# A change to a kernel

A Trainium2 kernel in raw Bass. Each change is traced through the code before it is run; then its result is given, and at the end why.

## The inputs

From the reference program:

~~~python
kernel_name = 'mk_gnn_resnorm_d2_gnn_r32_786f76'
~~~

The reference program's inputs, by name, type and shape:

~~~text
x: float32 [3125, 160]
src: int32 [103125]
dst: int32 [103125]
edge_attr_10: float32 [103125, 10]
edge_attr_4: float32 [103125, 4]
edge_attr_64: float32 [103125, 64]
node_vec1: float32 [3125, 1]
node_vec1_n2: float32 [3125, 1]
node_vec1_n3: float32 [3125, 1]
L0_gnn_lin1_ws: float32 [64, 64]
L0_gnn_lin1_wv: float32 [32, 32]
L0_gnn_fc_w1: float32 [64, 64]
L0_gnn_fc_w2: float32 [64, 224]
L0_gnn_sc_ws: float32 [64, 96]
L0_gnn_sc_wv: float32 [32, 32]
L0_gnn_lin2_ws: float32 [96, 96]
L0_gnn_lin2_wv: float32 [128, 32]
L1_gnn_Ws_sc_a: float32 [64, 64]
L1_gnn_Wv_sc_a: float32 [32, 32]
L1_gnn_Ws_sc_c: float32 [64, 64]
L1_gnn_Wv_sc_c: float32 [32, 32]
L1_gnn_Ws_l1_a: float32 [64, 64]
L1_gnn_Wv_l1_a: float32 [32, 32]
L1_gnn_Ws_l1_c: float32 [64, 64]
L1_gnn_Wv_l1_c: float32 [32, 32]
L1_gnn_W_fc1: float32 [10, 100]
L1_gnn_W_fc2: float32 [100, 192]
L1_gnn_Ws_l2_a: float32 [96, 96]
L1_gnn_Wv_l2_a: float32 [96, 96]
L1_gnn_Ws_l2_c: float32 [96, 96]
L1_gnn_Wv_l2_c: float32 [96, 96]
L1_gnn_Ws_l3: float32 [96, 64]
L1_gnn_Wv_l3: float32 [96, 32]
~~~

## The kernel

This version passes the check below. Parts that the changes do not touch are left out, as marked.

~~~python
import math
from contextlib import ExitStack
import concourse.bass as bass
from concourse import mybir
from concourse.alu_op_type import AluOpType as ALU
F32 = mybir.dt.float32
I32 = mybir.dt.int32
ACT = mybir.ActivationFunctionType
AX = mybir.AxisListType
P = 128
TILE = 128
GROUP = 2 * TILE
Q = 4
ITER = Q * GROUP
PAIR = TILE
BLOCK = 4 * TILE
WIN = 32
SUB = 8
NB = 5
S, V = 64, 32
D = S + 3 * V
EPS = 1e-5
INV_SQRT = lambda d: 1.0 / float(d) ** 0.5
class Layer:
    def __init__(self, vector_products, chunks):
        self.k = vector_products
        self.wn = 2 * S + V * self.k
        self.pn = 2 * S + 3 * V * self.k
        self.chunks = chunks
        self.units = sum(len(range(4)[c[2]]) for c in chunks)
R0A, R0B, R0C, R0D = 0, 3 * 96, 3 * 96 + 3 * 192, 4 * 96 + 3 * 192
R0_COLS = R0D + 96
R1S, R1V, R1W = 0, 4 * 128, 4 * 128 + 192
# ... lines 34 to 48 left out
def cross_parts():
    parts = []
    for k in range(3):
        a, b = R0A + 96 * k, R0B + 192 * k + 96
        for j, i, sign in (((k + 1) % 3, (k + 2) % 3, 1), ((k + 2) % 3, (k + 1) % 3, -1)):
            row, col = ((64, a), (96, a), (0, b))[i]
# ... lines 55 to 69 left out
def gnn_kernel(nc, ins, out, n_nodes, n_edges):
# ... lines 71 to 75 left out
    n_pad = n_steps * NB * P
    n_win = -(-n_nodes // SUB)
    n_rows = n_pad // P
    last_q = min(Q, max(2, -(-(n_edges - (n_iter - 1) * ITER) // GROUP)))
    node_at = node_iterations(n_nodes, n_edges, n_iter, n_rows)
    early = len(node_at)
    n_late = n_rows - early
    ahead_blocks = n_pairs - 3
    ahead = int(n_late > 0 and BLOCK * ahead_blocks >= -(-(early + 1) * P * n_edges // n_nodes) + BLOCK)
# ... lines 85 to 88 left out
    L0 = Layer(3, [(S, P, slice(1, 4), 0), (S + P, P, slice(1, 4), 3), (S + 2 * P, 96, slice(0, 1), 6),
                   (0, S, slice(0, 1), 7)])
    L1 = Layer(2, [(S, P, slice(1, 4), 0), (S + P, P, slice(0, 4, 3), 3), (0, S, slice(0, 1), 5)])
    U0, U1 = L0.units, L1.units
    with ExitStack() as ctx:
# ... lines 94 to 97 left out
        acc = sb("acc", [P, n_pad * U0])
# ... lines 99 to 103 left out
        iota = sb("iota", [P, WIN])
        window = sb("window", [P, SUB])
        ident = sb("ident", [P, P])
# ... lines 107 to 112 left out
        self0, lin1s, lin1v, r0 = (w[name] for name in ("self0", "lin1s", "lin1v", "r0"))
        l2t, l3 = w["l2t"][0:96], w["l3"][0:96]
        front = WEIGHTS["lin0"]
        r1 = sb("r1", [P, R1_COLS])
# ... lines 117 to 119 left out
        prod = sb("prod", [P, Q, 2, L0.pn])
        rows = sb("rows", [P, Q, 2, D])
        hot = sb("hot", [P, 2, 4, SUB])
        whot = sb("whot", [P, 2, 4, SUB, 4])
        sel = sb("sel", [P, 2, WIN, 4])
        part = sb("part", [P, 2, L0.pn])
        place = w["place"].rearrange("p (n a) -> p n a", a=4)
        xs_all = sb("xs", [P, n_pad])
        xv_all = sb("xv", [P, n_pad])
        xs = xs_all[0:S].rearrange("p (j n) -> p j n", j=n_steps)
        xv = xv_all[0:96].rearrange("p (j n) -> p j n", j=n_steps)
        comp = sb("comp", [96, 192])[:]
        h_out = sb("h_out", [P, 2, NB, D])
        flat_prod = prod[:].rearrange("p q h c -> p (q h c)")
        flat_rows = rows[:].rearrange("p q h c -> p (q h c)")
        flat_h = h_out[:].rearrange("p s t c -> p (s t c)")
        gate_in = flat_prod[:, 0:max(early, 1) * 96].rearrange("p (t c) -> p t c", c=96)
        assert early * 96 <= Q * 2 * L0.pn
        def tile_of(t, layer):
            return acc[:, t * layer.units * P:(t + 1) * layer.units * P]
# ... lines 140 to 157 stand in the diff
        base_s = [xs_all[:, t * P:t * P + S] for t in range(n_rows)]
        base_v = [xv_all[:, t * P:t * P + 96] for t in range(n_rows)]
        result = [tile_of(t, L1)[:, 0:D] for t in range(n_rows)]
        coef = sb("coef", [P, n_steps, 3, NB])
        am = sb("am", [P, n_steps, 2, NB])
        moments = sb("moments", [P, 6])
        stat = sb("stat", [P, n_rows + 1, 2])
        std = sb("std", [P, 2, n_rows + 1])
        stat2 = sb("stat2", [P, n_rows, 2])
        std2 = sb("std2", [P, 3, n_rows])
        zero = sb("zero", [P, 1])
        tiny = sb("tiny", [P, 1])
        eps = sb("eps", [P, 1])
# ... lines 171 to 174 left out
        pre_ps = bank[AGG_BANK[0]][:, WIN * U0:WIN * U0 + 192]
        h0_slots = [h_out[:, s] for s in range(2)]
        n0_ps = [ps[:, 512 * b:512 * b + NB * 256].rearrange("p (t c) -> p t c", t=NB)[:, :, 0:D] for b in (0, 3)]
# ... lines 178 to 180 left out
        loop_x = (bank[2][:, ride:ride + S], bank[2][:, ride + S:ride + D])
        loop_turned = (bank[6][:, ride:ride + P], bank[7][0:96, ride:ride + 2 * P])
        loop_lin = (bank[6][:, ride:ride + 2 * S], bank[7][:, ride:ride + 192])
        h_dram = [nc.dram_tensor(f"h{l}_rows", [(l + 1) * n_pad, D], F32).ap() for l in range(2)]
# ... lines 185 to 206 left out
        table_asked = sem("table_asked")
# ... lines 208 to 213 left out
        cells_cleared = sem("cells_cleared")
        n1_tile = sem("n1_tile")
        n1_xrow = sem("n1_xrow")
# ... lines 217 to 221 left out
        n1_std = sem("n1_std")
        n1_x1 = sem("n1_x1")
        n1_turned = sem("n1_turned")
        n1_copied = sem("n1_copied")
        n1_copied_act = sem("n1_copied_act")
        n1_lin = sem("n1_lin")
        n1_out = sem("n1_out")
        n1_out_act = sem("n1_out_act")
        n1_base = sem("n1_base")
        n1_stored = [sem(f"n1_stored{p}") for p in range(2)]
        late_stored = sem("late_stored")
# ... lines 233 to 243 left out
        n2_var = sem("n2_var")
# ... lines 245 to 249 left out
        n2_out_late = sem("n2_out_late")
        n2_stored = sem("n2_stored")
# ... lines 252 to 305 left out
        for k in range(3):
            for m in range(2):
                col = R1V + 96 * m + V * k
# ... lines 309 to 335 left out
        assert half <= 512 and n_tiles <= ITER and o + 4 <= Q * 2 * L0.pn and n_tiles <= Q * 2 * D
# ... lines 337 to 340 left out
        scaled = [
            (self0[0:S, 0:96], INV_SQRT(S)), (self0[0:96, 96:192], INV_SQRT(V)),
            (r0[:, 0:R0B], c0 * INV_SQRT(128)),
            (r0[:, R0B:R0C].rearrange("p (k m c) -> p k m c", k=3, m=2)[:, :, 0], c0 * INV_SQRT(96) * INV_SQRT(3)),
            (r0[:, R0B:R0C].rearrange("p (k m c) -> p k m c", k=3, m=2)[:, :, 1], c0 * INV_SQRT(128)),
            (r0[:, R0C:R0D], c0 * INV_SQRT(128)), (r0[:, R0D:R0D + 96], c0 * INV_SQRT(96)),
# ... lines 347 to 349 left out
        def at(ap, j):
            if isinstance(j, int):
                return ap[j]
            ap = ap[bass.ds(j, 1)]
            return ap.rearrange("o p c -> (o p) c" if len(ap.shape) == 3 else "o p t c -> (o p) t c")
        def step_rows(dram):
            return dram.rearrange("(j t p) c -> j p t c", t=NB, p=P)
        def row_scale(table, t, m):
            return table[:, t // NB, m, t % NB:t % NB + 1]
        class Link:
            def __init__(self, eng, s, start):
                self.eng, self.s, self.start, self.n = eng, s, start, 0
            def __call__(self, ins_):
                self.n += 1
                ins_.then_inc(self.s, 1)
                self.eng.wait_ge(self.s, self.start + self.n)
        class Edge:
            def __init__(self, n):
                self.loaded = sem(f"e{n}_loaded")
                self.mixed = sem(f"e{n}_mixed")
                self.hidden = sem(f"e{n}_hidden")
                self.weights = sem(f"e{n}_weights")
                self.index = [sem(f"e{n}_index{p}") for p in range(2)]
                self.rows = [sem(f"e{n}_rows{q}") for q in range(Q)]
                self.hot = sem(f"e{n}_hot")
                self.whot = sem(f"e{n}_whot")
                self.prod = sem(f"e{n}_prod")
                self.sel = sem(f"e{n}_sel")
                self.zsum = sem(f"e{n}_zsum")
                self.gsum = sem(f"e{n}_gsum")
                self.part = sem(f"e{n}_part")
                self.gpart = sem(f"e{n}_gpart")
                self.agg = sem(f"e{n}_agg")
                self.added = sem(f"e{n}_added")
                self.window = sem(f"e{n}_window")
        edge = [Edge(0), Edge(1)]
        edge_feats = [ins["edge64"], ins["edge10"]]
        def edge_loads(sp, l, part):
# ... lines 388 to 397 left out
            def body(i, par):
                hold(sp, e.mixed, i)
                features(i)
                for q in range(Q):
                    hold(sp, e.rows[q], 32 * i)
                nodes(i + 1, par)
            def store1(t):
                hold(sp, n1_out, t + 1)
                sp.dma_start(h_dram[1][t * P:t * P + P], loop_cell(t).h).then_inc(n1_stored[t % 2], 16)
# ... lines 407 to 427 left out
        def edge_gathers(pool, l):
            e = edge[l]
            def body(i, par):
                hold(pool, e.index[par], 8 * i + 16 - 8 * par)
                for q in groups(i):
                    hold(pool, e.prod, i * Q + q - Q + 1)
                    for h in range(2):
                        pool.indirect_dma_start(
                            out=rows[:, q, h], out_offset=None, in_=h_dram[l][0:n_pad],
                            in_offset=bass.IndirectOffsetOnAxis(ap=idx[:, par, 2 * q + h:2 * q + h + 1], axis=0),
                        ).then_inc(e.rows[q], 16)
            looped2(pool, n_iter, body)
        def edge_silu(act, l, layer):
            e = edge[l]
            wide = P if l == 0 else GROUP
            scale = INV_SQRT(64) if l == 0 else 1.0
            def silu(i, q):
# ... lines 445 to 447 left out
            def evict(b, slot):
                act.wait_ge(e.zsum, b + 1)
                wait(act, e.agg, b - 1)
                act.activation(part[:, slot, 0:layer.pn], bank[4 + slot][:, 0:layer.pn], ACT.Copy).then_inc(e.part, 1)
            def body(i):
# ... lines 453 to 460 left out
                if l == 0 and nodes_at(i, 0) is not None:
                    gate(nodes_at(i, 0), loop_cell(0))
                if l == 0 and nodes_at(i, 1) is not None:
                    root(nodes_at(i, 1), n_rows)
            def gate(t, c):
                act.wait_ge(n1_scaled, t + 1)
# ... lines 467 to 473 stand in the diff
            if l == 0:
                for i in range(n_iter - 1):
                    body(i)
            else:
# ... lines 478 to 485 stand in the diff
            act.wait_ge(g_scaled, 1)
            if early:
                act.activation(gate_in, gate_in, ACT.Sigmoid).then_inc(g_gates, 1)
            for t in range(early, n_rows):
                gate(t, own_cell(t))
            for t in range(early, n_rows):
                root(t, t)
# ... lines 493 to 501 stand in the diff
        def late_in(k):
            b = bank[(0, 6)[k % 2]]
            return b[:, 0:192], (b[:, 192:192 + S], b[:, 192 + S:192 + D])
        def late_turned(k):
            s, v = bank[(7, 2)[k % 2]], bank[(3, 1)[k % 2]]
            return s[:, 0:P], v[0:96, 0:2 * P].rearrange("p (m n) -> p m n", m=2)
        def late_lin(k):
            return bank[(4, 5)[k % 2]][:, 0:2 * D]
        def weights_of(l, q):
            b = 2 + 4 * (q % 2)
            if l == 1:
                return ps[:, 512 * b:512 * b + 2 * L1.wn].rearrange("p (h c) -> p h c", h=2)
# ... lines 514 to 516 left out
        def edge_tensor(pe, l, layer, general):
            e = edge[l]
            loads = 16 if l == 0 else 32
            agg = bank[AGG_BANK[l]][:, 0:WIN * layer.units].rearrange("p (n u) -> p n u", u=layer.units)
# ... lines 521 to 529 left out
            def radial(i, q, riding=True):
                pe.wait_ge(e.hidden, i * Q + q + 1)
                wait(pe, e.prod, i * Q + q - 1)
                if l == 0 and not general and riding:
# ... lines 534 to 538 left out
                    if q == 3 and nodes_at(i, 2) is not None:
                        turn(pe, nodes_at(i, 2), loop_cell(0), *loop_turned)
                    if q == 1 and nodes_at(i, 3) is not None:
                        t = nodes_at(i, 3)
                        pe.wait_ge(n1_copied, t + 1)
                        linear(pe, t, loop_cell(0), *loop_lin)
# ... lines 545 to 547 left out
                for h in range(2):
                    if l == 0:
                        r = slice(64 * h, 64 * h + 64)
                        mm = pe.matmul(w[:, h, 0:layer.wn], hidden[r, q * P:(q + 1) * P], w2_0[r], start=True,
                                       stop=True)
                    else:
                        c = (2 * q + h) * P
                        mm = pe.matmul(w[:, h, 0:layer.wn], hidden[:, c:c + P], w2_1[:], start=True, stop=True)
                mm.then_inc(e.weights, 1)
            def tile_sums(slot, summed):
                for t in range(4):
                    mm = pe.matmul(bank[4 + slot][SUB * 4 * t:SUB * 4 * (t + 1), 0:layer.pn],
                                   whot[:, slot, t].rearrange("p n a -> p (n a)"),
                                   prod[:, 2 * slot + t // 2, t % 2, 0:layer.pn], start=True, stop=True)
                mm.then_inc(summed, 1)
            def placed(slot):
                for m, (c, size, attrs, u) in enumerate(layer.chunks):
                    count = len(range(4)[attrs])
                    mm = pe.matmul(agg[0:size, :, u:u + count], part[:, slot, c:c + size], sel[:, slot, :, attrs],
                                   start=(m == 0), stop=(m == len(layer.chunks) - 1), skip_group_check=True)
                mm.then_inc(e.agg, 1)
# ... lines 569 to 618 left out
            if general:
                if l == 0 and early:
                    pe.sem_inc(n1_turned, early)
# ... lines 622 to 646 left out
            if l == 1:
                for t in range(left, n_rows):
# ... lines 649 to 651 left out
            if general:
# ... lines 653 to 656 left out
            for t in range(left, n_rows):
                k = t - early
                if general and k == 0 and early:
# ... lines 660 to 662 left out
            for t in range(early, n_rows):
                k, c = t - early, own_cell(t)
                if k >= 2:
                    pe.wait_ge(n1_copied, t - 1)
                    pe.wait_ge(n1_copied_act, k - 1)
                turn(pe, t, c, *late_turned(k))
                pe.wait_ge(n1_copied, t + 1)
                pe.wait_ge(n1_copied_act, k + 1)
                if k >= 2:
                    pe.wait_ge(n1_out_act, k - 1)
                    pe.wait_ge(n1_base, t - 1)
                o = late_lin(k).rearrange("p (m c) -> p m c", m=2)
                linear(pe, t, c, o[:, :, 0:S], o[:, :, S:D])
            if general:
                for t in range(early):
                    k, c = n_rows + t, own_cell(t)
                    wait(pe, n1_copied, k)
                    pe.wait_ge(n1_copied_act, n_late)
                    turn(pe, k, c, *late_turned(0))
                    pe.wait_ge(n1_copied, k + 1)
                    wait(pe, n1_base, k)
                    pe.wait_ge(n1_out_act, n_late)
# ... lines 685 to 742 stand in the diff
                dve.memset(acc[:, a:b], 0.0).then_inc(acc_freed, 1)
        def gated(dve, c, y):
            dve.tensor_tensor(y[:, 0:S], c.pre[:, 0:S], c.gates[:, 0:S], ALU.mult)
            return dve.tensor_tensor(
                y[:, S:D].rearrange("p (i c) -> p i c", i=3), c.pre[:, 96:192].rearrange("p (i c) -> p i c", i=3),
                spread(c.gates[:, S:96], 1, 3), ALU.mult)
# ... lines 749 to 762 stand in the diff
                ins_ = dve.tensor_scalar(c.zz_v[m], c.y[:, S:D], a[m], None, ALU.mult)
# ... lines 764 to 776 stand in the diff
            dve.scalar_tensor_tensor(out=r[:, 0:S], in0=o[:, 1, 0:S], scalar=row_scale(am, t, 1), in1=y[:, 0:S],
                                     op0=ALU.mult, op1=ALU.add)
            dve.scalar_tensor_tensor(out=r[:, S:D].rearrange("p (c i) -> p i c", i=3),
                                     in0=o[:, 1, S:D].rearrange("p (i c) -> p i c", i=3),
                                     scalar=row_scale(am, t, 1),
# ... lines 782 to 789 stand in the diff
            def weighted_hot(w, slot, hot_slot, count, nodes):
                r = rel[:, w] if isinstance(w, int) else rel[:, bass.ds(w, 1)].rearrange("p o t -> p (o t)")
                dve.tensor_tensor(hot[:, hot_slot], spread(nodes, 1, 4), spread(r, 2, SUB),
                                  ALU.is_equal).then_inc(e.hot, 1)
                dve.wait_ge(e.hot, count + 1)
                a = attr[:, 4 * w:4 * w + 4] if isinstance(w, int) else attr[:, bass.ds(w * 4, 4)]
                dve.tensor_tensor(whot[:, slot], spread(hot[:, hot_slot], 3, 4), spread(a, 2, SUB),
                                  ALU.mult).then_inc(e.whot, 1)
# ... lines 798 to 800 left out
            def products(i, q):
                dve.wait_ge(e.rows[q], 32 * i + 32)
                dve.wait_ge(e.weights, i * Q + q + 1)
                w = weights_of(l, q)
                dve.tensor_tensor(prod[:, q, :, 0:2 * S].rearrange("p h (k c) -> p h k c", k=2),
                                  w[:, :, 0:2 * S].rearrange("p h (k c) -> p h k c", k=2),
                                  spread(rows[:, q, :, 0:S], 2, 2), ALU.mult)
                for h in range(2):
                    ins_ = dve.tensor_tensor(
                        prod[:, q, h, 2 * S:layer.pn].rearrange("p (k i c) -> p k i c", k=layer.k, i=3),
                        spread(w[:, h, 2 * S:layer.wn].rearrange("p (k c) -> p k c", k=layer.k), 2, 3),
                        spread(rows[:, q, h, S:D].rearrange("p (i c) -> p i c", i=3), 1, layer.k), ALU.mult)
                ins_.then_inc(e.prod, 1)
            def add(w):
                s = first[0:1, w:w + 1] if isinstance(w, int) else first[0:1, bass.ds(w, 1)]
                offset = dve.value_load(s, min_val=0, max_val=n_nodes - 1) * U
                dve.wait_ge(e.agg, w + 1)
                wait(dve, e.added, w)
                a = acc[:, bass.ds(offset, WIN * U)]
                dve.tensor_tensor(a, a, bank[AGG_BANK[l]][:, 0:WIN * U], ALU.add).then_inc(e.added, 1)
            def every_window(w, slot):
# ... lines 822 to 826 left out
                dve.tensor_tensor(acc[:, 0:WIN * U], acc[:, 0:WIN * U], bank[AGG_BANK[l]][:, 0:WIN * U],
                                  ALU.add).then_inc(e.added, 1)
                dve.wait_ge(e.added, w * n_win + 1)
                dve.tensor_scalar(window[:], window[:], float(SUB), None, ALU.add).then_inc(e.window, 1)
                hold(dve, e.window, w * (n_win + 1) + 2)
                with dve.Fori(1, n_win) as v:
# ... lines 833 to 838 left out
                    dve.tensor_tensor(a, a, bank[AGG_BANK[l]][:, 0:WIN * U], ALU.add).then_inc(e.added, 1)
                    dve.wait_ge(e.added, count + 1)
                    dve.tensor_scalar(window[:], window[:], float(SUB), None, ALU.add).then_inc(e.window, 1)
                    dve.wait_ge(e.window, w * (n_win + 1) + v + 2)
            link = Link(dve, n2_chain, 0)
            step = Link(dve, n1_chain, 0)
            def body(i, node=None):
                for slot in range(2):
# ... lines 847 to 859 left out
                    if l == 0 and slot == 0 and nodes_at(i, 1) is not None:
# ... lines 861 to 864 left out
                        variance(dve, cell, n_rows, step).then_inc(n1_var, 1)
                    if l == 0 and slot == 0 and nodes_at(i, 2) is not None:
                        t = nodes_at(i, 2)
                        dve.wait_ge(n1_std, t + 1)
# ... lines 869 to 879 left out
                    if l == 0 and slot == 1 and nodes_at(i, 2) is not None:
                        t = nodes_at(i, 2)
                        dve.wait_ge(n1_turned, t + 1)
                        dve.tensor_copy(cell.ts, loop_turned[0])
                        dve.tensor_copy(cell.tv, loop_turned[1].rearrange("p (m n) -> p m n", m=2)).then_inc(
                            n1_copied, 1)
                    if l == 0 and slot == 0 and nodes_at(i, 3) is not None:
# ... lines 887 to 890 left out
                        h = loop_cell(t).h
                        dve.tensor_copy(h[:, 0:S], s[:, 0:S])
                        dve.tensor_copy(h[:, S:D], v[:, 0:96]).then_inc(n1_out, 1)
                if node is not None and l == 1:
                    node_rows(dve, node, bank[7][:, 0:2 * D], link)
            cell = loop_cell(0)
            left = 0
            if general:
                if l == 0 and early:
                    for signal in (n1_scaled, n1_var, n1_out, n1_x1, n1_copied, n1_base, n1_summed):
# ... lines 901 to 904 left out
            else:
# ... lines 906 to 916 left out
                if ahead and l == 0:
                    scaled_in(dve, early, late_in(0)[0], own_cell(early), n1_xrow).then_inc(n1_scaled, 1)
                add(n_pairs - 2)
                if ahead and l == 1:
                    node_rows(dve, early, late_sums(early), link)
# ... lines 922 to 932 stand in the diff
                deviation2(dve, 1)
                return
            dve.wait_ge(comp_placed, 16 * len(comp_parts))
            late = list(range(early, n_rows))
            def scale_late(t):
                scaled_in(dve, t, late_in(t - early)[0], own_cell(t), n1_xrow).then_inc(n1_scaled, 1)
            if general:
                for t in range(early):
                    c = own_cell(t)
                    scaled_in(dve, t, late_in(0)[0], c, n1_xrow)
                    dve.tensor_scalar(c.gates, late_in(0)[0][:, 0:96], row_scale(coef, t, 0), None, ALU.mult)
                    dve.wait_ge(n1_xrow, t + 1)
                    for m, r in enumerate((slice(0, S), slice(S, D))):
# ... lines 946 to 949 left out
            for t in late[(0 if general else ahead):2]:
                scale_late(t)
            for k, t in enumerate(late):
                c = own_cell(t)
                dve.wait_ge(n1_gates, t + 1)
                x_added(dve, t, c, late_in(k)[1], step)
                dve.sem_inc(n1_summed, 1)
                variance(dve, c, t, step).then_inc(n1_var, 1)
                if k + 2 < len(late):
                    scale_late(t + 2)
            for t in late:
                dve.wait_ge(n1_std, t + 1)
                normed(dve, t, own_cell(t), t, step)
# ... lines 963 to 969 stand in the diff
                for t in late:
                    if t * U0 * P < n_pad * U1:
                        dve.wait_ge(n1_base, n_rows)
                        dve.wait_ge(late_stored, 16 * n_late)
                        free(dve, t)
                return
# ... lines 976 to 982 stand in the diff
            dve.sem_inc(g_var, 1)
            if early:
                dve.wait_ge(g_std, 1)
            for t in range(early):
                normed(dve, t, own_cell(t), t, step)
            for p in range(2):
                wait(dve, n1_stored[p], 16 * ((early + 1 - p) // 2))
            for t in range(early):
                n, c, o = n_rows + t, own_cell(t), late_lin(0)
                dve.wait_ge(n1_turned, n + 1)
                dve.tensor_copy(c.ts, late_turned(0)[0])
                dve.tensor_copy(c.tv, late_turned(0)[1]).then_inc(n1_copied, 1)
                based(dve, n, t, c, o[:, D:D + S], o[:, D + S:2 * D]).then_inc(n1_base, 1)
                wait(dve, g_stored[t % 2], 16 * (t // 2))
                dve.tensor_copy(loop_cell(t).h, o[:, 0:D]).then_inc(g_out, 1)
            dve.wait_ge(late_stored, 16 * n_late)
            dve.wait_ge(n1_lin, n_rows + early)
            for t in range(n_rows):
                free(dve, t)
        halves = [range(0, early), range(early, n_rows)]
# ... lines 1003 to 1007 left out
        def deviation2(dve, m):
            if m >= len(halves):
                return
            r = slice(halves[m].start, halves[m].stop)
            dve.wait_ge(n2_std, m + 1)
            dve.reciprocal(std2[:, 1, r], std2[:, 0, r]).then_inc(n2_norm, 1)
            dve.wait_ge(n2_norm, 2 * m + 1)
            dve.scalar_tensor_tensor(out=std2[:, 2, r], in0=stat2[:, r, 0], scalar=-1.0, in1=std2[:, 1, r],
# ... lines 1016 to 1023 stand in the diff
                                  ALU.mult).then_inc(n2_out_dve, 1)
        @block.sync
        def _(sp):
            sp.dma_start(first_i, ins["first"]).then_inc(first_landed, 16)
            sp.dma_start(weights[:, 0:front], ins["weights"][:, 0:front]).then_inc(front_landed, 16)
            sp.dma_start(coef[:], ins["coef"]).then_inc(coef_landed, 16)
            def load0(j):
                sp.dma_start(xs[:, j], ins["xs"][j]).then_inc(n0_in[j], 16)
                sp.dma_start(xv[:, j], ins["xv"][j]).then_inc(n0_in[j], 16)
# ... lines 1033 to 1037 left out
            sp.dma_start(ident[:], ins["ident"]).then_inc(tables_landed, 16)
            for j in range(n_steps):
                hold(sp, n0_out, j + 1)
                sp.dma_start(step_rows(h_dram[0])[j], h0_slots[j % 2]).then_inc(n0_stored[j % 2], 16)
# ... lines 1042 to 1048 left out
            for q in range(Q):
                hold(sp, edge[0].rows[q], 32 * (n_iter if q < last_q else n_iter - 1))
            edge_loads(sp, 1, 0)
            hold(sp, near_ready, 1)
            aside = sp.value_load(flag[0:1, 1:2], min_val=0, max_val=1) * n_pad
            for p in range(2):
                hold(sp, n1_stored[p], 16 * ((early + 1 - p) // 2))
            for t in range(early):
                hold(sp, g_out, t + 1)
# ... lines 1058 to 1064 stand in the diff
                s = acc[:, a * U1 * P:(a + k) * U1 * P].rearrange("p (t c) -> p t c", t=k)[:, :, 0:D]
                d = out[a * P:(a + k) * P].rearrange("(t p) c -> p t c", p=P)
                sp.dma_start(d, s).then_inc(n2_stored, 16)
            stores = 0
            for tiles, done in ((by_dve, n2_out_dve), (by_act, n2_out_act), (by_pool, n2_out_pool)):
                for a in range(tiles.start, tiles.stop, 5):
                    b = min(a + 5, tiles.stop)
                    hold(sp, done, b - tiles.start)
                    store2(range(a, b))
# ... lines 1074 to 1080 stand in the diff
        def _(pool):
            edges = [2 * i - 2 for i in node_at] + [ahead_blocks] * ahead
            pool.memset(bound, 0.0).then_inc(bound_ready, 1)
            pool.wait_ge(bound_ready, 1)
            for t, w in enumerate(edges):
# ... lines 1086 to 1093 left out
            wait(pool, late_stored, 16 * n_late)
            edge_gathers(pool, 1)
            if early:
                pool.wait_ge(n2_norm, 2)
                for t in by_pool:
                    pool.tensor_scalar(result[t], result[t], stat2[:, t, 0:1], std2[:, 1, t:t + 1], ALU.subtract,
                                       ALU.mult).then_inc(n2_out_pool, 1)
        @block.scalar
        def _(act):
            act.wait_ge(zero_ready, 1)
            for t in range(n_rows):
                act.activation(tile_of(t, L0), zero[:].to_broadcast([P, U0 * P]), ACT.Copy).then_inc(acc_zeroed, 1)
# ... lines 1106 to 1108 left out
            edge_silu(act, 0, L0)
            edge_silu(act, 1, L1)
            for m, r in enumerate(halves):
                act.wait_ge(n2_var, r.stop)
                act.activation(std2[:, 0, r.start:r.stop], stat2[:, r.start:r.stop, 1], ACT.Sqrt,
                               bias=eps[:]).then_inc(n2_std, 1)
                if r.stop == early:
                    act.wait_ge(n2_norm, 2)
                    for t in by_act:
                        act.activation(result[t], result[t], ACT.Identity, bias=std2[:, 2, t:t + 1],
                                       scale=std2[:, 1, t:t + 1]).then_inc(n2_out_act, 1)
# ... lines 1120 to 1127 left out
        def _(pe):
# ... lines 1129 to 1133 left out
            for j in range(n_steps):
                pe.wait_ge(n0_in[j], 32)
                wait(pe, n0_out, j - 1)
                for t in range(NB):
                    x = slice(t * P, t * P + P)
                    pe.matmul(n0_ps[j % 2][:, t, 0:S], xs[:, j, x], lin0[0:S, 0:S], start=True, stop=True)
                    mm = pe.matmul(n0_ps[j % 2][:, t, S:D], xv[:, j, x], lin0[0:96, 96:192], start=True, stop=True)
                mm.then_inc(n0_mm, 1)
            pe.wait_ge(weights_landed, 16)
            pe.wait_ge(far_found, 1)
            for m, (a, b, c) in enumerate(((0, S, 0), (0, S, 64), (S, 96, 128), (S, 96, 160))):
                mm = pe.matmul(comp_ps[:, c:c + b - a], l2t[:, 96 * m:96 * m + 96], l3[:, a:b], start=True,
                               stop=True)
            mm.then_inc(comp_ready, 1)
            pe.wait_ge(tables_landed, 32)
            pe.matmul(far_turn_ps, far_max, ident[:], start=True, stop=True).then_inc(far_turned, 1)
# ... lines 1150 to 1156 left out
        def _(dve):
            dve.memset(r1[:], 0.0).then_inc(r1_cleared, 1)
            dve.memset(zero[:], 0.0).then_inc(zero_ready, 1)
            dve.memset(eps[:], EPS).then_inc(setup_step, 1)
            dve.memset(ones, 1.0).then_inc(first_cast, 1)
            link = Link(dve, setup_step, 1)
# ... lines 1163 to 1166 left out
            dve.tensor_scalar(lin0[0:S, 0:S], lin0[0:S, 0:S], INV_SQRT(S), None, ALU.mult).then_inc(front_scaled, 1)
            dve.tensor_scalar(lin0[0:96, 96:192], lin0[0:96, 96:192], INV_SQRT(V), None,
                              ALU.mult).then_inc(front_scaled, 1)
# ... lines 1170 to 1189 left out
            link(dve.tensor_tensor(far_shift, far_shift, far_shift, ALU.mult))
            link(dve.tensor_reduce(far_pair[:, 1:2], far_shift, AX.X, ALU.max))
            dve.tensor_reduce(far_max, far_pair, AX.X, ALU.max).then_inc(far_found, 1)
            dve.wait_ge(bound_ready, early + ahead + 1)
            link(dve.tensor_tensor(late, bound, first_f.rearrange("o (w t) -> o w t", t=4)[:, :, 0], ALU.subtract))
            link(dve.tensor_reduce(late_max, late, AX.X, ALU.max))
            link(dve.tensor_scalar(flag_late, late_max, 0.0, None, ALU.is_gt))
            for j in range(n_steps):
                dve.wait_ge(n0_mm, j + 1)
                wait(dve, n0_stored[j % 2], 16 * (j // 2))
                dve.tensor_tensor(h0_slots[j % 2], n0_ps[j % 2], spread(coef[:, j, 0], 2, D),
                                  ALU.mult).then_inc(n0_out, 1)
            dve.wait_ge(far_turned, 1)
            link(dve.tensor_reduce(far_row, far_turn_ps, AX.X, ALU.max))
            link(dve.tensor_scalar(flag_far, far_row, 1.0, None, ALU.is_gt))
            link(dve.tensor_tensor(flag_f, flag_far, flag_late, ALU.max))
            link(dve.tensor_scalar(flag_near, flag_f, -1.0, 1.0, ALU.mult, ALU.add))
# ... lines 1207 to 1209 left out
            link(dve.tensor_copy(flag_all, flag_ps))
            link(dve.tensor_tensor(far, dst_f, rel_flat, ALU.subtract))
            link(dve.scalar_tensor_tensor(out=rel_flat, in0=far, scalar=flag_all, in1=rel_flat, op0=ALU.mult,
                                          op1=ALU.add))
            link(dve.tensor_scalar(far_shift, shift[:], flag_all, None, ALU.mult))
            link(dve.tensor_tensor(shift[:], shift[:], far_shift, ALU.subtract))
            dve.wait_ge(comp_ready, 1)
            g = c1 * C_X
            dve.tensor_scalar(comp[0:64, :], comp_ps[0:64], g, None, ALU.mult).then_inc(comp_scaled, 1)
            dve.tensor_scalar(comp[64:96, 0:128], comp_ps[64:96, 0:128], g * INV_SQRT(3), None,
                              ALU.mult).then_inc(comp_scaled, 1)
            dve.tensor_scalar(comp[64:96, 128:192], comp_ps[64:96, 128:192], g, None,
                              ALU.mult).then_inc(comp_scaled, 1)
            dve.memset(bank[AGG_BANK[0]], 0.0).then_inc(banks_cleared, 1)
            dve.wait_ge(weights_landed, 16)
            for tile, factor in scaled:
                dve.tensor_scalar(tile, tile, factor, None, ALU.mult).then_inc(weights_scaled, 1)
            dve.wait_ge(weights_scaled, len(scaled))
            for tile, factor in signed:
                dve.tensor_scalar(tile, tile, factor, None, ALU.mult).then_inc(weights_scaled, 1)
            dve.wait_ge(acc_zeroed, n_rows)
            for p in range(2):
# ... lines 1232 to 1238 stand in the diff
            wait(dve, acc_freed, len([t for t in range(n_rows) if t * U0 * P < n_pad * U1]))
            dve.wait_ge(n1_copied_act, n_late)
            dve.wait_ge(n1_out_act, n_late)
            dve.wait_ge(g_gates, int(early > 0))
            dve.memset(bank[AGG_BANK[1]], 0.0).then_inc(banks_cleared, 1)
            branched(dve, edge_vector, 1, L1)
def placed_weights(given):
    import numpy as np
    tiles = {name: np.zeros((P, cols), np.float32) for name, cols in WEIGHTS.items()}
    def put(name, row, col, block):
        tiles[name][row:row + block.shape[0], col:col + block.shape[1]] = block
    g0 = {name[len("L0_gnn_"):]: np.asarray(a) for name, a in given.items() if name.startswith("L0_gnn_")}
    g1 = {name[len("L1_gnn_"):]: np.asarray(a) for name, a in given.items() if name.startswith("L1_gnn_")}
    for h in range(2):
        put("w1_0", S * h, S * h, g0["fc_w1"])
        put("w1_1", 32 * h, 0, g1["W_fc1"])
        for col, a, b in ((0, 0, 128), (128, 192, 224), (160, 160, 192), (192, 128, 160)):
            put("w2_0", S * h, col, g0["fc_w2"][:, a:b])
    for col, a, b in ((0, 0, 128), (128, 160, 192), (160, 128, 160)):
        put("w2_1", 0, col, g1["W_fc2"][:, a:b])
    put("lin0", 0, 0, g0["lin1_ws"])
    put("self0", 0, 0, g0["sc_ws"])
    for i in range(3):
        put("lin0", V * i, 96 + V * i, g0["lin1_wv"])
        put("self0", V * i, 96 + V * i, g0["sc_wv"])
    for m, part in enumerate(("l1_a", "sc_a", "l1_c", "sc_c")):
        put("lin1s", S * (m // 2), S * (m % 2), g1[f"Ws_{part}"])
        for i in range(3):
            put("lin1v", V * i, 96 * m + V * i, g1[f"Wv_{part}"])
    lin2s, lin2v = g0["lin2_ws"], g0["lin2_wv"]
    put("r0", 0, R0D, lin2s[0:64])
    for k in range(3):
        put("r0", 0, R0A + 96 * k + V * k, lin2v[0:64])
        put("r0", V + V * k, R0B + 192 * k, lin2s[64:96])
        put("r0", V * k, R0C + V * k, lin2v[64:96])
    for row, col, _ in cross_parts():
        put("r0", row, col, lin2v[96:128])
    for m, part in enumerate(("Ws_l2_a", "Ws_l2_c", "Wv_l2_a", "Wv_l2_c")):
# ... lines 1277 to 1279 left out
    row, node, part = np.arange(P)[:, None, None], np.arange(WIN)[None, :, None], np.arange(4)
    put("place", 0, 0, np.where(row % 4 == part, node - row // 4 % SUB, -2 * WIN).reshape(P, 4 * WIN))
    return np.concatenate(list(tiles.values()), 1)
def kernel(x, src, dst, edge_attr_10, edge_attr_4, edge_attr_64, node_vec1, node_vec1_n2, node_vec1_n3, **weights):
# ... lines 1284 to 1291 left out
    n_pad = n_steps * NB * P
# ... lines 1293 to 1300 left out
    coef = np.concatenate([pad(a, n_pad) for a in (node_vec1, node_vec1_n2, node_vec1_n3)], 1)
# ... lines 1302 to 1324 left out
~~~

## The check

Each version is built for the chip and then run in the instruction-level simulator with its race detector on. The run must end, and the outputs must be finite and agree with the reference within bounds. A version can fail by a data race, a semaphore race, a deadlock, NaN or inf, wrong values, a read of memory that it has not written, or a refusal by the build. The simulator fills memory that was never written with NaN and refuses most reads of bytes that still belong to an earlier tile.

## Change 1, to the kernel above

~~~diff
--- before.py
+++ after.py
@@ -140,18 +140,21 @@
         def unit(layer, t, u):
             return tile_of(t, layer).rearrange("p (n u) -> p n u", u=layer.units)[:, :, u]
         class Cell:
-            def __init__(self, a, gates, tv, h):
-                self.pre, self.gates = a[:, 0:192], gates
-                self.y = a[:, 288:448]
-                zz = a[:, 448:768]
-                self.zz = zz.rearrange("p (m c) -> p m c", m=2)
+            def __init__(self, a, gates, tv, h, m=P):
+                self.m = m
+                self.pre, self.gates = a[0:m, 0:192], gates[0:m]
+                self.y = a[0:m, 288:448]
+                zz = a[0:m, 448:768]
+                self.zz = zz
                 self.zz_s = zz[:, 0:2 * S]
                 self.zz_v = [zz[:, 2 * S + 96 * m:2 * S + 96 * m + 96] for m in range(2)]
-                self.ts, self.tv, self.h = a[:, 768:896], tv, h
+                self.ts, self.tv, self.h = a[:, 768:768 + m], tv[:, :, 0:m], h[0:m]
+        def rows_of(t):
+            return min(P, max(WIN, -(-(n_nodes - t * P) // WIN) * WIN))
         def own_cell(t):
             a = tile_of(t, L0)
             return Cell(a, gate_in[:, t] if t < early else a[:, 192:288],
-                        a[0:96, 448:704].rearrange("p (m n) -> p m n", m=2), a[:, 0:D])
+                        a[0:96, 448:704].rearrange("p (m n) -> p m n", m=2), a[:, 0:D], rows_of(t))
         def loop_cell(t):
             return Cell(flat_h, flat_h[:, 192:288], flat_h[0:96, 896:1152].rearrange("p (m n) -> p m n", m=2),
                         flat_h[:, 1152 + D * (t % 2):1152 + D * (t % 2) + D])
@@ -467,7 +470,8 @@
                 act.activation(c.gates, c.pre[:, 0:96], ACT.Sigmoid).then_inc(n1_gates, 1)
             def root(t, col):
                 act.wait_ge(n1_var, t + 1)
-                act.activation(std[:, 0, col:col + 1], stat[:, col, 1:2], ACT.Sqrt, bias=eps[:]).then_inc(n1_std, 1)
+                m = rows_of(t)
+                act.activation(std[0:m, 0, col:col + 1], stat[0:m, col, 1:2], ACT.Sqrt, bias=eps[0:m]).then_inc(n1_std, 1)
             act.wait_ge(e.mixed, 1)
             for q in range(Q):
                 silu(0, q)
@@ -478,8 +482,7 @@
                 looped(act, n_iter - 1, body)
             evict(2 * n_iter - 3, 1)
             evict(2 * n_iter - 2, 0)
-            if l == 0:
-                act.activation(tiny[:], zero[:], ACT.Sigmoid).then_inc(table_asked, 1)
+            act.activation(tiny[:], zero[:], ACT.Sqrt if l else ACT.Sigmoid).then_inc(table_asked, 1)
             evict(2 * n_iter - 1, 1)
             if l == 1:
                 return
@@ -493,9 +496,9 @@
             for t in range(early, n_rows):
                 k, c = t - early, own_cell(t)
                 act.wait_ge(n1_turned, t + 1)
-                act.activation(c.tv, late_turned(k)[1], ACT.Copy).then_inc(n1_copied_act, 1)
+                act.activation(c.tv, late_turned(k)[1][:, :, 0:c.m], ACT.Copy).then_inc(n1_copied_act, 1)
                 act.wait_ge(n1_lin, t + 1)
-                act.activation(c.h, late_lin(k)[:, 0:D], ACT.Copy).then_inc(n1_out_act, 1)
+                act.activation(c.h, late_lin(k)[0:c.m, 0:D], ACT.Copy).then_inc(n1_out_act, 1)
             act.wait_ge(g_var, 1)
             if early:
                 act.activation(std[:, 0, 0:early], stat[:, 0:early, 1], ACT.Sqrt, bias=eps[:]).then_inc(g_std, 1)
@@ -685,58 +688,63 @@
                     o = late_lin(0).rearrange("p (m c) -> p m c", m=2)
                     linear(pe, k, c, o[:, :, 0:S], o[:, :, S:D])
         def x_turned(pe, t, o):
-            x = slice(t % NB * P, t % NB * P + P)
-            pe.transpose(o[0], xs[:, t // NB, x], ident[0:S, 0:S])
-            pe.transpose(o[1], xv[:, t // NB, x], ident[0:96, 0:96]).then_inc(n1_xrow, 1)
+            m = rows_of(t)
+            x = slice(t % NB * P, t % NB * P + m)
+            pe.transpose(o[0][0:m], xs[:, t // NB, x], ident[0:S, 0:S])
+            pe.transpose(o[1][0:m], xv[:, t // NB, x], ident[0:96, 0:96]).then_inc(n1_xrow, 1)
         def node_in(pe, t, pre, x):
             node_sums(pe, 0, t, pre)
             x_turned(pe, t, x)
         def turn(pe, n, c, s, v):
             pe.wait_ge(n1_x1, n + 1)
             v = v if len(v.shape) == 3 else v.rearrange("p (m n) -> p m n", m=2)
+            r = c.m
             for m in range(2):
-                pe.transpose(v[:, m], c.zz_v[m], ident[:])
-            pe.transpose(s, c.zz_s, ident[:]).then_inc(n1_turned, 1)
+                pe.transpose(v[:, m, 0:r], c.zz_v[m], ident[0:r, 0:r])
+            pe.transpose(s[:, 0:r], c.zz_s, ident[0:r, 0:r]).then_inc(n1_turned, 1)
         def linear(pe, n, c, s, v):
             v = v if len(v.shape) == 3 else v.rearrange("p (m c) -> p m c", m=2)
             s = s if len(s.shape) == 3 else s.rearrange("p (m c) -> p m c", m=2)
+            s, v = s[0:c.m], v[0:c.m]
             pe.matmul(s, c.ts, lin1s[:], start=True, stop=True)
             pe.matmul(v, c.tv[:, 0], lin1v[0:96, 0:192], start=True, stop=False)
             pe.matmul(v, c.tv[:, 1], lin1v[0:96, 192:384], start=False, stop=True).then_inc(n1_lin, 1)
         def late_sums(t):
             return bank[6 + t % 2][:, 0:2 * D]
         def node_sums(pe, l, t, o):
+            m = rows_of(t)
+            o = o[0:m]
             if l == 0:
                 pe.wait_ge(weights_scaled, len(scaled) + len(signed))
-                x = slice(t % NB * P, t % NB * P + P)
+                x = slice(t % NB * P, t % NB * P + m)
                 pe.matmul(o[:, 0:96], xs[:, t // NB, x], self0[0:S, 0:96], start=True, stop=False)
                 pe.matmul(o[:, 96:192], xv[:, t // NB, x], self0[0:96, 96:192], start=False, stop=False,
                           skip_group_check=True)
                 for u in range(3):
-                    pe.matmul(o[:, 96:192], unit(L0, t, u), r0[:, R0A + 96 * u:R0A + 96 * u + 96], start=False,
+                    pe.matmul(o[:, 96:192], unit(L0, t, u)[:, 0:m], r0[:, R0A + 96 * u:R0A + 96 * u + 96], start=False,
                               stop=False, skip_group_check=True)
                 for u in range(3, 6):
                     b, n = R0B + 192 * (u - 3), 192 if u < 5 else 96
-                    pe.matmul(o[:, 0:n], unit(L0, t, u), r0[:, b:b + n], start=False, stop=False,
+                    pe.matmul(o[:, 0:n], unit(L0, t, u)[:, 0:m], r0[:, b:b + n], start=False, stop=False,
                               skip_group_check=True)
-                pe.matmul(o[:, 96:192], unit(L0, t, 6), r0[:, R0C:R0C + 96], start=False,
+                pe.matmul(o[:, 96:192], unit(L0, t, 6)[:, 0:m], r0[:, R0C:R0C + 96], start=False,
                           stop=True, skip_group_check=True)
-                pe.matmul(o[:, 0:96], unit(L0, t, 7), r0[:, R0D:R0D + 96], start=False,
+                pe.matmul(o[:, 0:96], unit(L0, t, 7)[:, 0:m], r0[:, R0D:R0D + 96], start=False,
                           stop=True).then_inc(n1_tile, 1)
             else:
                 pe.wait_ge(comp_placed, 16 * len(comp_parts))
                 o = o.rearrange("p (m c) -> p m c", m=2)
-                for m, u in enumerate((5, 0, 1, 4)):
-                    pe.matmul(o[:, :, 0:S], unit(L1, t, u), r1[:, R1S + 128 * m:R1S + 128 * m + 128],
-                              start=(m == 0), stop=(m == 3))
-                pe.matmul(o[:, :, S:D], unit(L1, t, 3), r1[:, R1V:R1V + 192], start=True, stop=False)
+                for n, u in enumerate((5, 0, 1, 4)):
+                    pe.matmul(o[:, :, 0:S], unit(L1, t, u)[:, 0:m],
+                              r1[:, R1S + 128 * n:R1S + 128 * n + 128], start=(n == 0), stop=(n == 3))
+                pe.matmul(o[:, :, S:D], unit(L1, t, 3)[:, 0:m], r1[:, R1V:R1V + 192], start=True, stop=False)
                 for k in range(3):
-                    mm = pe.matmul(o[:, :, S + V * k:S + V * k + V], unit(L1, t, k), r1[:, R1W:R1W + 64],
+                    mm = pe.matmul(o[:, :, S + V * k:S + V * k + V], unit(L1, t, k)[:, 0:m], r1[:, R1W:R1W + 64],
                                    start=False, stop=(k == 2))
                 mm.then_inc(n2_tile, 1)
         def scaled_in(dve, t, o, c, done):
             dve.wait_ge(done, t + 1)
-            return dve.tensor_scalar(c.pre, o, row_scale(coef, t, 0), None, ALU.mult)
+            return dve.tensor_scalar(c.pre, o[0:c.m], row_scale(coef, t, 0), None, ALU.mult)
         def free(dve, t):
             a, b = t * U0 * P, min((t + 1) * U0 * P, n_pad * U1)
             if a < b:
@@ -749,14 +757,15 @@
         def x_added(dve, n, c, x, step):
             step(gated(dve, c, c.y))
             dve.wait_ge(n1_xrow, n + 1)
-            dve.tensor_tensor(c.y[:, 0:S], c.y[:, 0:S], x[0], ALU.add)
-            step(dve.tensor_tensor(c.y[:, S:D], c.y[:, S:D], x[1], ALU.add))
+            dve.tensor_tensor(c.y[:, 0:S], c.y[:, 0:S], x[0][0:c.m], ALU.add)
+            step(dve.tensor_tensor(c.y[:, S:D], c.y[:, S:D], x[1][0:c.m], ALU.add))
         def variance(dve, c, col, step):
-            step(dve.bn_stats(moments[:], c.y))
-            return dve.bn_aggr(stat[:, col], moments[:])
+            step(dve.bn_stats(moments[0:c.m], c.y))
+            return dve.bn_aggr(stat[0:c.m, col], moments[0:c.m])
         def normed(dve, t, c, col, step):
-            step(dve.reciprocal(std[:, 1, col:col + 1], std[:, 0, col:col + 1]))
-            step(dve.tensor_scalar(c.y, c.y, stat[:, col, 0:1], std[:, 1, col:col + 1], ALU.subtract, ALU.mult))
+            m = c.m
+            step(dve.reciprocal(std[0:m, 1, col:col + 1], std[0:m, 0, col:col + 1]))
+            step(dve.tensor_scalar(c.y, c.y, stat[0:m, col, 0:1], std[0:m, 1, col:col + 1], ALU.subtract, ALU.mult))
             a = [row_scale(coef, t, m) for m in range(2)]
             for m in range(2):
                 dve.tensor_scalar(c.zz_s[:, S * m:S * m + S], c.y[:, 0:S], a[m], None, ALU.mult)
@@ -764,13 +773,14 @@
             ins_.then_inc(n1_x1, 1)
         def based(dve, n, t, c, s, v):
             dve.wait_ge(n1_lin, n + 1)
-            dve.tensor_tensor(base_s[t], c.y[:, 0:S], s, ALU.add)
-            return dve.tensor_tensor(base_v[t], c.y[:, S:D], v, ALU.add)
+            dve.tensor_tensor(base_s[t][0:c.m], c.y[:, 0:S], s[0:c.m], ALU.add)
+            return dve.tensor_tensor(base_v[t][0:c.m], c.y[:, S:D], v[0:c.m], ALU.add)
         def node_rows(dve, t, o, link):
             dve.wait_ge(n2_tile, t + 1)
-            o = o.rearrange("p (m c) -> p m c", m=2)
-            y, r = loop_cell(0).y, result[t]
-            for c, b in ((slice(0, S), base_s[t]), (slice(S, D), base_v[t])):
+            n = rows_of(t)
+            o = o[0:n].rearrange("p (m c) -> p m c", m=2)
+            y, r = loop_cell(0).y[0:n], result[t][0:n]
+            for c, b in ((slice(0, S), base_s[t][0:n]), (slice(S, D), base_v[t][0:n])):
                 ins_ = dve.scalar_tensor_tensor(out=y[:, c], in0=o[:, 0, c], scalar=row_scale(am, t, 0), in1=b,
                                                 op0=ALU.mult, op1=ALU.add)
             link(ins_)
@@ -782,8 +792,8 @@
                                      in1=y[:, S:D].rearrange("p (i c) -> p i c", i=3),
                                      op0=ALU.mult, op1=ALU.add).then_inc(n2_read, 1)
             dve.wait_ge(n2_read, t + 1)
-            link(dve.bn_stats(moments[:], r))
-            dve.bn_aggr(stat2[:, t], moments[:]).then_inc(n2_var, 1)
+            link(dve.bn_stats(moments[0:n], r))
+            dve.bn_aggr(stat2[0:n, t], moments[0:n]).then_inc(n2_var, 1)
         def edge_vector(dve, l, layer, general):
             e = edge[l]
             U = layer.units
@@ -922,11 +932,11 @@
                     left += 1
                 add(n_pairs - 1)
             if l == 1:
+                if not general:
+                    deviation2(dve, 0)
+                    scalings2(dve)
                 for t in range(left, n_rows):
                     node_rows(dve, t, late_sums(t), link)
-                    if not general and t == min(early + ahead, n_rows - 1):
-                        deviation2(dve, 0)
-                        scalings2(dve)
                 if general:
                     deviation2(dve, 0)
                     scalings2(dve)
@@ -963,7 +973,7 @@
             for k, t in enumerate(late):
                 c, o = own_cell(t), late_lin(k)
                 dve.wait_ge(n1_turned, t + 1)
-                dve.tensor_copy(c.ts, late_turned(k)[0]).then_inc(n1_copied, 1)
+                dve.tensor_copy(c.ts, late_turned(k)[0][:, 0:c.m]).then_inc(n1_copied, 1)
                 dve.wait_ge(n1_out_act, k + 1)
                 based(dve, t, t, c, o[:, D:D + S], o[:, D + S:2 * D]).then_inc(n1_base, 1)
             if not general:
@@ -976,7 +986,7 @@
             dve.wait_ge(g_gates, 1) if early else None
             for t in range(early):
                 c = own_cell(t)
-                o = c.zz.rearrange("p m c -> p (m c)")[:, 0:D]
+                o = c.zz[:, 0:D]
                 step(gated(dve, c, o))
                 step(dve.tensor_tensor(c.y, c.y, o, ALU.add))
                 step(variance(dve, c, t, step))
@@ -1016,8 +1026,9 @@
                                      op0=ALU.mult, op1=ALU.mult).then_inc(n2_norm, 1)
             if r.stop == n_rows:
                 for t in range(early, n_rows):
-                    dve.tensor_scalar(result[t], result[t], stat2[:, t, 0:1], std2[:, 1, t:t + 1], ALU.subtract,
-                                      ALU.mult).then_inc(n2_out_late, 1)
+                    m = rows_of(t)
+                    dve.tensor_scalar(result[t][0:m], result[t][0:m], stat2[0:m, t, 0:1], std2[0:m, 1, t:t + 1],
+                                      ALU.subtract, ALU.mult).then_inc(n2_out_late, 1)
         def scalings2(dve):
             for t in by_dve:
                 dve.tensor_scalar(result[t], result[t], stat2[:, t, 0:1], std2[:, 1, t:t + 1], ALU.subtract,
@@ -1058,7 +1069,7 @@
                 sp.dma_start(h_dram[1][bass.ds(aside + t * P, P)], loop_cell(t).h).then_inc(g_stored[t % 2], 16)
             for t in range(early, n_rows):
                 hold(sp, n1_out_act, t - early + 1)
-                sp.dma_start(h_dram[1][t * P:t * P + P], own_cell(t).h).then_inc(late_stored, 16)
+                sp.dma_start(h_dram[1][t * P:t * P + rows_of(t)], own_cell(t).h).then_inc(late_stored, 16)
             edge_loads(sp, 1, 1)
             def store2(tiles):
                 a, k = tiles.start, len(tiles)
@@ -1074,7 +1085,8 @@
                     stores += 1
             for t in range(early, n_rows):
                 hold(sp, n2_out_late, t - early + 1)
-                store2(range(t, t + 1))
+                m = rows_of(t)
+                sp.dma_start(out[t * P:t * P + m], result[t][0:m]).then_inc(n2_stored, 16)
                 stores += 1
             sp.wait_ge(n2_stored, 16 * stores)
         @block.gpsimd
@@ -1232,7 +1244,8 @@
                 dve.wait_ge(n0_stored[p], 16 * ((n_steps + 1 - p) // 2))
             dve.memset(flat_h[:, 0:1152 + 2 * D], 0.0).then_inc(cells_cleared, 1)
             dve.memset(stat[:], 0.0).then_inc(cells_cleared, 1)
-            dve.wait_ge(cells_cleared, 2)
+            dve.memset(stat2[:], 0.0).then_inc(cells_cleared, 1)
+            dve.wait_ge(cells_cleared, 3)
             dve.wait_ge(tables_landed, 32)
             dve.wait_ge(attr_landed, 16)
             branched(dve, edge_vector, 0, L0)
~~~

### Trace

1. The diff in order:
   - `Cell` takes `m` and slices `pre`, `gates`, `y`, `zz`, `ts`, `tv`, `h`. `zz` becomes flat. `rows_of(t)` is new, and `own_cell` passes it.
   - `root` slices `std`, `stat`, `eps`.
   - ACT's `tiny` activation and its `table_asked` increment now run for both layers.
   - The late ACT copies are sliced.
   - PE: `x_turned`, `turn`, `linear` and `node_sums` are limited to m.
   - DVE: `scaled_in`, `x_added`, `variance`, `normed`, `based` and `node_rows` are limited to m.
   - `deviation2(0)` and `scalings2` move before the last `node_rows` loop.
   - The late `ts` copy is sliced, and the general path's use of `zz` drops its rearrange.
   - Late scaling and both late stores are limited to m rows.
   - `stat2` is cleared, and `cells_cleared` is waited to 3.

2. Values of `rows_of`. It is `min(128, max(32, ceil32(n_nodes - 128t)))`. The node count is not printed in the kernel code. `n_pad` is `n_steps * 640`. As an illustration, 2000 nodes give n_pad 3200 and 25 tiles. Tiles 0 to 14 have m = 128, tile 15 has 80 nodes left so m = 96, and tiles 16 to 24 have m = 32. Every start partition stays 0, and each m is a whole number of quadrants.

3. Does a comprehension variable damage `m` in `Cell.__init__`? `for m in range(2)` is inside a list comprehension, so it does not leak, and `768:768 + m` uses the argument. In `normed`, the plain `for m in range(2)` comes after the last use of m as a row count. In `node_sums`, the L1 loop variable became `n`, which keeps m intact for `[:, 0:m]`.

4. PE shapes at m = 32. `turn` takes `zz_v` [32, 96] with `ident[0:32, 0:32]` into `v[:, m, 0:32]`, which is [96, 32]. `zz_s` [32, 128] goes to [128, 32]. DVE copies `late_turned(k)[0][:, 0:32]` to `c.ts` [128, 32], and ACT copies [96, 2, 32] to `c.tv`. `linear` contracts 128 and 96 partitions into `s[0:32]` and `v[0:32]`. Nothing reads a PSUM row that was not written. Bits set by the matmuls cover whole quadrants, as the Trainium skill's PSUM page states, and in `turn` and `linear` each group still begins with `start=True`.

5. Are early tiles full? Loop cells have m = 128, while `x_turned` uses `rows_of(t)`. An early tile needs its edges finished before the loop ends, so the partial tile should be late. `node_iterations` is left out. `own_cell(early)` for the ahead tile uses the sliced forms on every engine.

6. The moved `deviation2(dve, 0)` waits for `n2_std >= 1`. ACT gives that after `n2_var >= early`. If `left` were below `early`, DVE would wait on itself. The ahead branch calls `node_rows(dve, early, ...)` before this point, and that waits for `n2_tile >= early + 1`. The tiles are counted in order, so 0..early-1 are done and `left` becomes early + 1. Without ahead, the lines that set `left` are left out; the same schedule implies `early`. ACT has passed its last evict once PE has the last `agg`, for which `add(n_pairs - 1)` waits. No cycle shows. `deviation2` raises `n2_norm` to 2, which releases ACT and Pool, and the late half takes counts 3 and 4 as before.

7. Does ACT read unwritten `stat2` rows? The half-wide Sqrt reads all 128 partitions of `stat2[:, r, 1]`, while bn_aggr writes only `0:n`. `dve.memset(stat2[:], 0.0)` closes it: sqrt(0 + EPS) is finite, and so is its reciprocal. `cells_cleared` rises 1, 2, 3 from one engine, and DVE waits for 3.

8. `tiny` is now written twice by ACT, with whole evict chains and PE semaphores between. The Trainium skill's TensorE page calls ACT strict FIFO. `table_asked` reaches 2, and no printed wait is hurt by a larger value.

9. DRAM. `h_dram[1]` rows past m of a late tile are no longer written. Gathers read only the listed rows, and real sources are below n_nodes. The padding value of the index list is in left-out lines. Output rows past m are also unwritten. `out` must have n_pad rows for the old stores to fit, and the return slicing is left out.

10. Aliasing. `free` still clears whole L0 columns, so the unwritten rows of `result[t]` hold aggregates that nothing later reads. `base_s[t][0:m]` is what `node_rows` reads, with equal m.

11. Scalar operands, checked one by one. `root` uses `eps[0:m]` and `normed` uses `stat[0:m, col, 0:1]` and `std[0:m, 1, ...]`. Late scaling uses `stat2[0:m, t, 0:1]` and `std2[0:m, ...]`. All of these match their m.
   `scaled_in` is `dve.tensor_scalar(c.pre, o[0:c.m], row_scale(coef, t, 0), ...)`. The helper is unchanged: `return table[:, t // NB, m, t % NB:t % NB + 1]`, which is [128, 1]. With m = 32 the output and input have 32 partitions and the scalar 128.

12. Does any line slice it afterwards? In `normed`, `a = [row_scale(coef, t, m) ...]` goes straight into writes of `c.zz_s` and `c.zz_v`, which have m rows. In `node_rows`, `row_scale(am, t, 0)` and `row_scale(am, t, 1)` go with `o[0:n]` and `r` of n rows. No slice follows in any of the four places, so the mismatch exists for every late tile with m < 128.

13. What does it mean? A [P, 1] operand is read per partition, and the SBUF page of the Trainium skill says an instruction carries one `num_active_channels` count. A scalar access pattern of 128 partitions beside 32 therefore describes an operand that the instruction cannot hold separately. Hardware would simply read the first 32, with right values. A builder or simulator that compares shapes would refuse 128 against 32. No printed passing line pairs a taller pointer scalar with shorter tensors. The Trainium skill does not say whether the builder compares them.

14. Weighing. Waits, counts, PSUM rows and the `stat2` clear all hold on the printed lines. The one irregular spot is the unsliced `row_scale`, met at the first partial late tile while the kernel is built, on every schedule. Unwritten output and DRAM rows are lesser, hidden risks. The forecast leans to a refusal over mismatched partition counts. A pass remains quite possible if only the output's count is used.

Verdict before the run: the build refuses it (chance of passing: 50 in 100).

### Result

The version was refused by the build.

~~~text
AssertionError: tensor_scalar scalar1 partition size mismatch: AP[0] has 128 partitions, AP[1] has 64 partitions
  line 1136, in branched: edges(eng, l, layer, False)
  line 961, in edge_vector: scale_late(t)
  line 948, in scale_late: scaled_in(dve, t, late_in(t - early)[0], own_cell(t), n1_xrow).then_inc(n1_scaled, 1)
  line 747, in scaled_in: return dve.tensor_scalar(c.pre, o[0:c.m], row_scale(coef, t, 0), None, ALU.mult)
~~~

## Trying a fix

Steps 11 and 12 found it. `AP[0]` with 128 partitions is `row_scale(coef, t, 0)`; `AP[1]` with 64 is `o[0:c.m]` in `scaled_in`, so `rows_of(t)` is 64. Slicing inside `row_scale` also mends the same slip in `normed` and `node_rows`.

~~~diff
--- before.py
+++ after.py
@@ -359,5 +359,5 @@
             return dram.rearrange("(j t p) c -> j p t c", t=NB, p=P)
         def row_scale(table, t, m):
-            return table[:, t // NB, m, t % NB:t % NB + 1]
+            return table[0:rows_of(t), t // NB, m, t % NB:t % NB + 1]
         class Link:
             def __init__(self, eng, s, start):
~~~

Each printed `row_scale` call with a late tile now gets `rows_of(t)` partitions, the height of its input and output. Loop cells keep 128 rows, so an early tile must be full, which is likely. No wait, count or allocation changes. What the refusal may have hidden remains: the second write of `tiny`, the earlier `deviation2(dve, 0)`, and padding gathers from unwritten rows of `h_dram[1]`. None shows a fault in printed lines, so a pass is more likely than not. Chance of passing: 77 in 100.

The patched version passed the check.

The pass confirms the sliced `row_scale` and shows that the accesses listed as remaining risks, the padding gathers included, fail nothing in this check; the patched version was not run on a chip. The patch cures the fault for the check, adds no ordering and gives up no part of the change. That early tiles are full rested on left-out lines. The printed code shows no other place to mend.

## Why change 1 failed

The deciding rule comes from the message: the builder requires `scalar1` of `tensor_scalar` to have the same partition count as the tensor it is compared with. The Trainium skill's VectorE page describes such an operand as [P, 1], read per partition.

Before the change `c.pre` and `o` kept all 128 partitions, so the full-height scalar matched.

On a chip. The build refuses this version, so no program exists and nothing reaches a chip.

The trace in hindsight. The forecast was right, and steps 11 and 12 decided it.

Step 2's 2000 nodes were an illustration; the message shows a tile with 64 rows. Step 13 left open whether the builder compares the scalar's height, and the message settles that it does.

Steps 5 and 6 rested on left-out lines, `node_iterations` and the lines that set `left`. Step 9 rested on the unseen index padding and the return slicing. The refusal settles none of these. The patched version keeps the m-row stores, the moved `deviation2(dve, 0)` and the gather source `h_dram[l][0:n_pad]`, and it passed. So none of them fails this check on its inputs, though the left-out lines themselves stay unseen.

To carry over. When a change cuts tensor operands to fewer partitions, follow every per-partition scalar operand through its helper, because this builder demands the same partition count of `scalar1` as of the tensors.
